# A change to a kernel

A Trainium2 kernel in Tile for eight cores. Each change is traced through the code before it is run; then its result is given, and at the end why.

## The inputs

From the reference program:

~~~python
kernel_name = 'mk_decoder_postln_d1_seqx_r8_4e7def'
~~~

The reference program's inputs, by name, type and shape, before any split over the cores:

~~~text
x: bfloat16 [128, 64, 128]
ctx_1024: bfloat16 [128, 64, 128]
L0_attn_Wq: bfloat16 [128, 128]
L0_attn_bq: bfloat16 [128]
L0_attn_Wk: bfloat16 [128, 128]
L0_attn_bk: bfloat16 [128]
L0_attn_Wv: bfloat16 [128, 128]
L0_attn_bv: bfloat16 [128]
L0_attn_Wg: bfloat16 [128, 128]
L0_attn_bg: bfloat16 [128]
L0_attn_Wo: bfloat16 [128, 128]
L0_attn_bo: bfloat16 [128]
L0_attn_gamma: bfloat16 [128]
L0_attn_beta: bfloat16 [128]
L0_xattn_wq_w: bfloat16 [128, 128]
L0_xattn_wq_b: bfloat16 [128]
L0_xattn_wk_w: bfloat16 [128, 128]
L0_xattn_wk_b: bfloat16 [128]
L0_xattn_wv_w: bfloat16 [128, 128]
L0_xattn_wv_b: bfloat16 [128]
L0_xattn_wo_w: bfloat16 [128, 128]
L0_xattn_wo_b: bfloat16 [128]
L0_ffn_w_qkv: bfloat16 [128, 384]
L0_ffn_w_o: bfloat16 [128, 128]
L0_ffn_g1: bfloat16 [128]
L0_ffn_b1: bfloat16 [128]
L0_ffn_wg: bfloat16 [128, 8]
L0_ffn_w1: bfloat16 [8, 128, 512]
L0_ffn_bb1: bfloat16 [8, 512]
L0_ffn_w2: bfloat16 [8, 512, 128]
L0_ffn_bb2: bfloat16 [8, 128]
L0_ffn_g2: bfloat16 [128]
L0_ffn_b2: bfloat16 [128]
~~~

## The kernel

This version passes the check below.

~~~python
import contextlib
import math
import ml_dtypes
import numpy as np
from concourse import mybir
BF = mybir.dt.bfloat16
F32 = mybir.dt.float32
ACTF = mybir.ActivationFunctionType
ALU = mybir.AluOpType
AX = mybir.AxisListType
NT = 1024
RS8 = 1.0 / math.sqrt(8.0)
ET_ = mybir.EngineType
MANUAL = None
NS = 4
W = NT // NS
NB = 16 // NS
NTI = 8 // NS
NG = 4 // NS
OFFS = [0, 4, 8, 12]
LNEXP = "natural_log_exp_and_others"
GELU = "gelu_apprx_tanh_and_others"
def input_shard_spec():
    ax = ("core_a", "core_b", "hbm")
    return {"x": (ax, None, None), "ctx_1024": (ax, None, None)}
def tables():
    p = np.arange(128)
    q = np.arange(64)
    ident = np.eye(128)
    cen = np.eye(128) - 1.0 / 128
    ones = np.full((128, 128), 1.0 / 128)
    cmask = (q[None, :] >= (p % 64)[:, None]).astype(np.float64)
    d = q[None, :] - (p % 64)[:, None]
    ret = np.where(d >= 0, np.power(0.99, np.maximum(d, 0)) * RS8, 0.0)
    cb = np.concatenate([ident, cen, ones, cmask, ret], axis=1).astype(ml_dtypes.bfloat16)
    pm = ((p[:, None] % 32) // 16 == np.arange(2)[None, :]).astype(np.float64)
    par = ((p[:, None] % 16) // 8 == np.arange(2)[None, :]).astype(np.float64)
    d = q[None, :] - (p % 64)[:, None]
    ret = np.where(d >= 0, np.power(0.99, np.maximum(d, 0)) * RS8, 0.0)
    eps = np.full((128, 1), 1e-5)
    cf = np.concatenate([pm, par, ret, eps], axis=1).astype(np.float32)
    return cb, cf
def kernel(tc, ins, outs):
    nc = tc.nc
    cb_np, cf_np = tables()
    cb_d = nc.inline_tensor(cb_np, name="cb_tab")
    cf_d = nc.inline_tensor(cf_np, name="cf_tab")
    V, S, T, G, SP = nc.vector, nc.scalar, nc.tensor, nc.gpsimd, nc.sync
    with (
        tc.sbuf_pool(name="const", bufs=1) as cp,
        tc.sbuf_pool(name="act", bufs=1) as ap_,
        tc.sbuf_pool(name="work", bufs=2) as wp,
    ):
        def after(inst, earlier):
            for e in earlier:
                tc.add_manual_dep(inst, e.name, mybir.DependencyInfo(mybir.DependencyClass.NoSync, mybir.DependencyReason.DATA), reason="order")
        acts = []
        def table(name):
            i = S.preload_act_table_set(name)
            after(getattr(i, "ins", i), acts)
            acts.clear()
            return getattr(i, "ins", i)
        def actq(**kw):
            i = S.activation(**kw)
            acts.append(getattr(i, "ins", i))
            return acts[-1]
        S.preload_act_table_set("sigmoid_and_others")
        xin = ap_.tile([128, 8, 128], BF, name="xin")
        cin = ap_.tile([128, 8, 128], BF, name="cin")
        cb = cp.tile([128, cb_np.shape[1]], BF, name="cb")
        cf = cp.tile([128, cf_np.shape[1]], F32, name="cf")
        xv = ins["x"].rearrange("b s d -> (b s) d").rearrange("(t p) d -> p t d", p=128)
        cv = ins["ctx_1024"].rearrange("b s d -> (b s) d").rearrange("(t p) d -> p t d", p=128)
        def wload(eng, key, shape=None, src=None, name=None):
            a = ins[key]
            t = cp.tile(shape or list(a.shape), BF, name=name or key)
            eng.dma_start(out=t[:], in_=src if src is not None else a[:, :])
            return t
        vec1 = ["L0_attn_bg", "L0_attn_bk", "L0_attn_bq", "L0_attn_gamma", "L0_attn_beta", "L0_attn_bo"]
        vec2 = ["L0_xattn_wq_b", "L0_xattn_wk_b", "L0_xattn_wv_b", "L0_xattn_wo_b", "L0_ffn_g1", "L0_ffn_b1"]
        rows1 = cp.tile([32, 128], BF, name="rows1")
        rows2 = cp.tile([32, 128], BF, name="rows2")
        SP.dma_start(out=xin[:, 0:4, :], in_=xv[:, 0:4, :])
        S.dma_start(out=cb[:], in_=cb_d[:, :])
        SP.dma_start(out=xin[:, 4:8, :], in_=xv[:, 4:8, :])
        wk = wload(S, "L0_attn_Wk")
        wq = wload(SP, "L0_attn_Wq")
        S.dma_start(out=cf[:], in_=cf_d[:, :])
        wv = wload(SP, "L0_attn_Wv")
        wg = wload(S, "L0_attn_Wg")
        for i, v in enumerate(vec1):
            G.dma_start(out=rows1[i:i + 1, :], in_=ins[v].rearrange("(o d) -> o d", o=1))
        bvb = cp.tile([128, 128], BF, name="bvb")
        S.dma_start(out=bvb[:], in_=ins["L0_attn_bv"][:].partition_broadcast(128))
        x_wk = wload(SP, "L0_xattn_wk_w")
        x_wv = wload(SP, "L0_xattn_wv_w")
        SP.dma_start(out=cin[:], in_=cv)
        wo = wload(SP, "L0_attn_Wo")
        x_wq = wload(SP, "L0_xattn_wq_w")
        x_wo = wload(SP, "L0_xattn_wo_w")
        for i, v in enumerate(vec2):
            G.dma_start(out=rows2[i:i + 1, :], in_=ins[v].rearrange("(o d) -> o d", o=1))
        f_qkv = wload(SP, "L0_ffn_w_qkv")
        f_wo = wload(SP, "L0_ffn_w_o")
        f_wg = wload(SP, "L0_ffn_wg")
        f_bb2 = wload(SP, "L0_ffn_bb2")
        f_bb1 = wload(SP, "L0_ffn_bb1")
        w1 = wload(SP, "L0_ffn_w1", [128, 8, 512], ins["L0_ffn_w1"].rearrange("e d f -> d e f"))
        w2 = wload(SP, "L0_ffn_w2", [128, 8, 4, 128], ins["L0_ffn_w2"].rearrange("e (p c) d -> p e c d", c=4))
        g2b = cp.tile([128, 128], BF, name="g2b")
        b2b = cp.tile([128, 128], BF, name="b2b")
        for t, k in ((g2b, "L0_ffn_g2"), (b2b, "L0_ffn_b2")):
            SP.dma_start(out=t[:], in_=ins[k][:].partition_broadcast(128))
        ID = cb[:, 0:128]
        CEN = cb[:, 128:256]
        ONE = cb[:, 256:384]
        MSK = cb[:, 384:448]
        RETB = cb[:, 448:512]
        PAR = [cf[:, 2 + j:3 + j] for j in range(2)]
        RET = cf[:, 4:68]
        EPS = cf[:, 68:69]
        vx1 = ap_.tile([128, 16, 8, 32], BF, name="vx1")
        vx2 = ap_.tile([128, 16, 8, 18], BF, name="vx2")
        vx3 = ap_.tile([128, 16, 8, 18], BF, name="vx3")
        V.memset(vx1[:], 0.0)
        for v in (vx2, vx3):
            V.memset(v[:], 0.0)
            for h2 in range(2):
                G.memset(v[64 * h2:64 * h2 + 64, :, :, 9 * h2 + 8:9 * h2 + 9], 1.0)
        mhalf = cp.tile([128, 8], F32, name="mhalf")
        V.memset(mhalf[:], -0.5)
        psum = tc.psum_pool(name="psA", bufs=3)
        pp = psum.__enter__()
        def mi(n=512, dt=F32):
            return pp.tile([128, n], dt, name="mi", tag="mi", bufs=2)
        def zct(st):
            return pp.tile([128, W], F32, name="zc", tag="zc", bufs=2)[:]
        def sc():
            return pp.tile([128, 1024], F32, name="sc", tag="sc", bufs=2)
        def big(name):
            return ap_.tile([128, NT], BF, name=name)
        xT, cT, qT, oT, x1T, x2T, gT, nT, hT = [
            big(n) for n in ("xT", "cT", "qT", "oT", "x1T", "x2T", "gT", "nT", "hT")]
        qm = ap_.tile([128, 2, NT], BF, name="qm")
        kp, k2p = [ap_.tile([128, 16, 2, 64], BF, name=n) for n in ("kp", "k2p")]
        pT = ap_.tile([128, 4, 4, 4, 2, 64], BF, name="pT")
        osb = ap_.tile([128, 8, 128], BF, name="osb")
        rall = ap_.tile([128, 8, 32], F32, name="rall")
        cols1 = cp.tile([128, 32], F32, name="cols1")
        cols2 = cp.tile([128, 32], F32, name="cols2")
        colsb = cp.tile([128, 2, 32], BF, name="colsb")
        mb = cp.tile([128, 2], F32, name="mb")
        bb1c = cp.tile([128, 4, 8], F32, name="bb1c")
        pmw = cp.tile([128, 2, W], BF, name="pmw")
        V.tensor_copy(out=pmw[:], in_=cf[:, 0:2].unsqueeze(2).to_broadcast([128, 2, W]))
        cbias = cp.tile([128, 2], F32, name="cbias")
        woc = cp.tile([128, 128], BF, name="woc")
        fwoc = cp.tile([128, 128], BF, name="fwoc")
        xw = {n: cp.tile([128, 128], BF, name="xw" + n) for n in "qkvo"}
        def col(v):
            if v in vec1:
                i = vec1.index(v)
                return cols1[:, i:i + 1]
            i = vec2.index(v)
            return cols2[:, i:i + 1]
        def colb(v):
            if v in vec1:
                i = vec1.index(v)
                return colsb[:, 0, i:i + 1]
            i = vec2.index(v)
            return colsb[:, 1, i:i + 1]
        def hs(st):
            return slice(st * W, st * W + W)
        def h5(hf):
            return slice(hf * 512, hf * 512 + 512)
        def transpose_in(src, dst, st, ev):
            pt = mi(1024, BF)
            for t in range(NTI):
                T.transpose(pt[:, t * 128:(t + 1) * 128], src[:, st * NTI + t, :], ID)
            ev(dst[:, hs(st)], pt[:, 0:W])
        def vcopy(o, i):
            V.tensor_copy(out=o, in_=i)
        def scopy(o, i):
            S.activation(out=o, in_=i, func=ACTF.Copy)
        def proj(lhsT, rhsT, st):
            pt = mi()
            T.matmul(pt[:, 0:W], lhsT=lhsT, rhs=rhsT[:, hs(st)], start=True, stop=True)
            return pt[:, 0:W]
        def vadd(dst, pt, st, bias):
            if bias is None:
                V.tensor_copy(out=dst[:, hs(st)], in_=pt)
            else:
                V.tensor_scalar(out=dst[:, hs(st)], in0=pt, scalar1=bias, scalar2=None, op0=ALU.add)
        def kpar(dst, pt, st, bias, dve=False):
            o = dst[:, st * NB:st * NB + NB, :, :]
            pv = pt.rearrange("p (b k) -> p b k", b=NB)
            if bias is None:
                S.activation(out=o[:, :, 0, :], in_=pv, func=ACTF.Copy, scale=PAR[0])
                V.tensor_scalar(out=o[:, :, 1, :], in0=pv, scalar1=PAR[1], scalar2=None, op0=ALU.mult)
            elif dve:
                for h2 in range(2):
                    V.tensor_scalar(out=o[:, :, h2, :], in0=pv, scalar1=bias[0], scalar2=PAR[h2], op0=ALU.add, op1=ALU.mult)
            else:
                S.activation(out=o[:, :, 0, :], in_=pv, func=ACTF.Identity, scale=PAR[0], bias=bias[1])
                V.tensor_scalar(out=o[:, :, 1, :], in0=pv, scalar1=bias[0], scalar2=PAR[1], op0=ALU.add, op1=ALU.mult)
        def qmask(st):
            V.tensor_tensor(out=qm[:, :, hs(st)], in0=qT[:, hs(st)].unsqueeze(1).to_broadcast([128, 2, W]), in1=pmw[:], op=ALU.mult)
        def vproj(srcT, wvt, st, g4, bias=None):
            pt = mi()
            pv = pt[:, 0:256].rearrange("p (b a e) -> p b a e", b=4, e=8)
            wr = wvt.rearrange("p (a h e) -> p a h e", h=2, e=8)
            for h2 in range(2):
                o = pv[64 * h2:64 * h2 + 64]
                if bias is not None:
                    br = bias.rearrange("p (a h e) -> p a h e", h=2, e=8)
                    T.matmul(o, lhsT=ONE[:, 0:64], rhs=br[:, :, h2, :].unsqueeze(1).to_broadcast([128, 4, 8, 8]),
                             start=True, stop=False, tile_position=(0, 64 * h2))
                for bi in range(4):
                    b = g4 * 4 + bi
                    T.matmul(o[:, bi], lhsT=srcT[:, b * 64:b * 64 + 64], rhs=wr[:, :, h2, :],
                             start=bias is None, stop=bias is None or bi == 3, tile_position=(0, 64 * h2))
            return pv
        def vevac(pv, vx, g4, w, engs):
            for h2 in range(2):
                r = slice(64 * h2, 64 * h2 + 64)
                engs[h2](vx[r, g4 * 4:g4 * 4 + 4, :, h2 * w:h2 * w + 8], pv[r])
        def groups(st):
            return range(st * NG, st * NG + NG)
        def scores(kp_, g4, gp):
            pt = sc()
            for bi in range(4):
                b = g4 * 4 + bi
                for gi in range(2):
                    g = 2 * gp + gi
                    r = slice(32 * g, 32 * g + 32)
                    T.matmul(pt[:, gi * 512 + bi * 128:gi * 512 + (bi + 1) * 128], lhsT=kp_[r, b, :, :],
                             rhs=qm[r, :, b * 64:b * 64 + 64], start=True, stop=True, tile_position=(32 * g, 0))
            return pt[:].rearrange("p (x q) -> p x q", q=64)
        def pdst(g4, gp):
            return pT[:, g4, 2 * gp:2 * gp + 2].rearrange("p g b j q -> p (g b j) q")
        def mask(m, n):
            return m.unsqueeze(1).to_broadcast([128, n, 64])
        def plhs(b, pr_):
            return pT[:, b // 4, pr_ // 2, b % 4, pr_ % 2, :]
        def ln_tail(zc, bias, dst, st):
            sq = wp.tile([128, W], BF, name=f"sq{st}")
            if bias is None:
                S.activation(out=sq[:], in_=zc, func=ACTF.Square)
            else:
                S.activation(out=sq[:], in_=zc, func=ACTF.Square, bias=bias)
            yield
            pv = mi()
            T.matmul(pv[:, 0:W], lhsT=ONE, rhs=sq[:], start=True, stop=True)
            lnv = wp.tile([128, W], F32, name=f"lnv{st}")
            S.activation(out=lnv[:], in_=pv[:, 0:W], func=ACTF.Ln, bias=EPS)
            yield
            rs = wp.tile([128, W], F32, name=f"rs{st}")
            actq(out=rs[:], in_=lnv[:], func=ACTF.Exp, scale=-0.5)
            yield
            if bias is None:
                V.tensor_tensor(out=dst[:, hs(st)], in0=zc, in1=rs[:], op=ALU.mult)
            else:
                V.scalar_tensor_tensor(out=dst[:, hs(st)], in0=zc, scalar=bias, in1=rs[:], op0=ALU.add, op1=ALU.mult)
            yield
        def prep1():
            pr = mi(1024, BF)
            T.transpose(pr[:, 0:len(vec1)], rows1[0:len(vec1), :], ID[0:len(vec1), 0:len(vec1)])
            V.tensor_copy(out=cols1[:, 0:len(vec1)], in_=pr[:, 0:len(vec1)])
            V.tensor_copy(out=colsb[:, 0, 0:len(vec1)], in_=pr[:, 0:len(vec1)])
            V.tensor_scalar(out=mb[:, 0:1], in0=col("L0_attn_bk"), scalar1=PAR[0], scalar2=None, op0=ALU.mult)
        def prep_k():
            for nm, src in (("k", x_wk), ("v", x_wv)):
                pt = mi()
                T.matmul(pt[:, 0:128], lhsT=src[:], rhs=ID, start=True, stop=True)
                S.activation(out=xw[nm][:], in_=pt[:, 0:128], func=ACTF.Copy)
            pr = mi(1024, BF)
            T.transpose(pr[:, 0:len(vec2)], rows2[0:len(vec2), :], ID[0:len(vec2), 0:len(vec2)])
            V.tensor_copy(out=cols2[:, 0:len(vec2)], in_=pr[:, 0:len(vec2)])
            V.tensor_copy(out=colsb[:, 1, 0:len(vec2)], in_=pr[:, 0:len(vec2)])
            V.tensor_scalar(out=mb[:, 1:2], in0=col("L0_xattn_wk_b"), scalar1=PAR[0], scalar2=None, op0=ALU.mult)
        def center(src, dst):
            sm = cp.tile([128, 1], F32, name="sm", tag="sm", bufs=2)
            V.tensor_reduce(out=sm[:], in_=src[:], axis=AX.X, op=ALU.add)
            V.tensor_scalar(out=sm[:], in0=sm[:], scalar1=1.0 / 128, scalar2=None, op0=ALU.mult)
            V.tensor_scalar(out=dst[:], in0=src[:], scalar1=sm[:], scalar2=None, op0=ALU.subtract)
        def prep_o():
            center(wo, woc)
            pt = mi()
            T.matmul(pt[:, 0:1], lhsT=CEN, rhs=colb("L0_attn_bo"), start=True, stop=True)
            V.tensor_copy(out=cbias[:, 0:1], in_=pt[:, 0:1])
        def prep_q():
            pt = mi()
            T.matmul(pt[:, 0:128], lhsT=x_wq[:], rhs=ID, start=True, stop=True)
            S.activation(out=xw["q"][:], in_=pt[:, 0:128], func=ACTF.Copy)
            pt = mi()
            T.matmul(pt[:, 0:128], lhsT=x_wo[:], rhs=CEN, start=True, stop=True)
            S.activation(out=xw["o"][:], in_=pt[:, 0:128], func=ACTF.Copy)
            pt = mi()
            T.matmul(pt[:, 0:1], lhsT=CEN, rhs=colb("L0_xattn_wo_b"), start=True, stop=False)
            T.matmul(pt[:, 0:1], lhsT=xw["o"][:], rhs=colb("L0_xattn_wv_b"), start=False, stop=True)
            V.tensor_copy(out=cbias[:, 1:2], in_=pt[:, 0:1])
        def prep_f():
            center(f_wo, fwoc)
            pr = mi(1024, BF)
            for c in range(4):
                T.transpose(pr[:, c * 8:c * 8 + 8], f_bb1[0:8, c::4], ID[0:8, 0:8])
            V.tensor_copy(out=bb1c[:], in_=pr[:, 0:32].rearrange("p (c e) -> p c e", c=4))
        def stage_gate(st):
            pt = proj(wg[:], xT, st)
            actq(out=gT[:, hs(st)], in_=pt, func=ACTF.Sigmoid, bias=col("L0_attn_bg"))
        def ctx_kv(st):
            transpose_in(cin, cT, st, vcopy)
            kpar(k2p, proj(xw["k"][:], cT, st), st, (col("L0_xattn_wk_b"), mb[:, 1:2]))
            yield
            for g4 in groups(st):
                vevac(vproj(cT, xw["v"][:], st, g4), vx2, g4, 9, (scopy, vcopy))
                yield
        def softmax_pv(vx, st, rbase):
            for tp in range(NTI // 2):
                po = mi()
                pov = po[:, 0:288].rearrange("p (t a w) -> p t a w", t=2, a=8)
                for ti in range(2):
                    t = st * NTI + tp * 2 + ti
                    for bb in range(2):
                        b = 2 * t + bb
                        for pr_ in range(8):
                            T.matmul(pov[64 * bb:64 * bb + 64, ti, pr_, :], lhsT=plhs(b, pr_),
                                     rhs=vx[:, b, pr_, :], start=True, stop=True, tile_position=(0, 64 * bb))
                pw = po[:, 0:288].rearrange("p (x w) -> p x w", w=9)
                t0 = st * NTI + tp * 2
                r = rall[:, rbase + t0 // 2, :]
                V.reciprocal(out=r, in_=pw[:, :, 8])
                V.tensor_tensor(out=osb[:, t0:t0 + 2, :].rearrange("p t (h e) -> p (t h) e", e=8),
                                in0=pw[:, :, 0:8], in1=r.unsqueeze(2).to_broadcast([128, 32, 8]), op=ALU.mult)
                yield
            pt = mi(1024, BF)
            for ti in range(NTI):
                T.transpose(pt[:, ti * 128:(ti + 1) * 128], osb[:, st * NTI + ti, :], ID)
            V.tensor_copy(out=oT[:, hs(st)], in_=pt[:, 0:W])
            yield
        def attn_softmax(kp_, vx, st, rbase, causal):
            for g4 in groups(st):
                for gp in range(2):
                    pt = scores(kp_, g4, gp)
                    o = pdst(g4, gp)
                    S.activation(out=o, in_=pt, func=ACTF.Exp, scale=RS8)
                    if causal and gp == 0:
                        G.tensor_tensor(out=o[:, 0:8], in0=o[:, 0:8], in1=mask(MSK, 8), op=ALU.mult)
                        V.tensor_tensor(out=o[:, 8:16], in0=o[:, 8:16], in1=mask(MSK, 8), op=ALU.mult)
                    elif causal:
                        V.tensor_tensor(out=o, in0=o, in1=mask(MSK, 16), op=ALU.mult)
                    yield
            yield from softmax_pv(vx, st, rbase)
        def stream(st):
            kpar(kp, proj(wk[:], xT, st), st, (col("L0_attn_bk"), mb[:, 0:1]), dve=st == 0)
            vadd(qT, proj(wq[:], xT, st), st, col("L0_attn_bq"))
            yield
            qmask(st)
            for g4 in groups(st):
                vevac(vproj(xT, wv[:], st, g4, bvb[:]), vx1, g4, 8, (scopy, scopy))
            yield
            for g4 in groups(st):
                for gp in range(2):
                    pt = scores(kp, g4, gp)
                    o = pdst(g4, gp)
                    if gp == 0:
                        tmp = wp.tile([128, 16, 64], BF, name=f"sraw{st}")
                        S.activation(out=tmp[:], in_=pt, func=ACTF.Copy)
                        G.tensor_tensor(out=o[:, 0:8], in0=tmp[:, 0:8], in1=mask(RETB, 8), op=ALU.mult)
                        V.tensor_tensor(out=o[:, 8:16], in0=tmp[:, 8:16], in1=mask(RETB, 8), op=ALU.mult)
                    else:
                        V.tensor_tensor(out=o, in0=pt, in1=mask(RET, 16), op=ALU.mult)
                    yield
            po = mi()
            vf = vx1[:].rearrange("p b (a r) w -> p b a (r w)", r=2)
            for bi in range(NB):
                b = st * NB + bi
                for par in range(2):
                    for a in range(4):
                        T.matmul(po[32 * a:32 * a + 32, bi * 64:bi * 64 + 64], lhsT=vf[:, b, a, 16 * par:16 * par + 32],
                                 rhs=plhs(b, 2 * a + par), start=(par == 0), stop=(par == 1),
                                 tile_position=(0, 32 * a))
            S.activation(out=oT[:, hs(st)], in_=po[:, 0:W], func=ACTF.Copy)
            yield
            zc = zct(st)
            T.matmul(zc, lhsT=CEN, rhs=oT[:, hs(st)], start=True, stop=True)
            yield from ln_tail(zc, None, nT, st)
            V.tensor_scalar(out=nT[:, hs(st)], in0=nT[:, hs(st)], scalar1=col("L0_attn_gamma"), scalar2=col("L0_attn_beta"),
                            op0=ALU.mult, op1=ALU.add)
            V.tensor_tensor(out=nT[:, hs(st)], in0=nT[:, hs(st)], in1=gT[:, hs(st)], op=ALU.mult)
            zc = zct(st)
            T.matmul(zc, lhsT=CEN, rhs=xT[:, hs(st)], start=True, stop=False)
            T.matmul(zc, lhsT=woc[:], rhs=nT[:, hs(st)], start=False, stop=True)
            yield
            yield from ln_tail(zc, cbias[:, 0:1], x1T, st)
            vadd(qT, proj(xw["q"][:], x1T, st), st, col("L0_xattn_wq_b"))
            qmask(st)
            yield
            yield from attn_softmax(k2p, vx2, st, 0, False)
            zc = zct(st)
            T.matmul(zc, lhsT=CEN, rhs=x1T[:, hs(st)], start=True, stop=False)
            T.matmul(zc, lhsT=xw["o"][:], rhs=oT[:, hs(st)], start=False, stop=True)
            yield
            yield from ln_tail(zc, cbias[:, 1:2], x2T, st)
            kpar(kp, proj(f_qkv[:, 128:256], x2T, st), st, None)
            vadd(qT, proj(f_qkv[:, 0:128], x2T, st), st, None)
            yield
            qmask(st)
            for g4 in groups(st):
                vevac(vproj(x2T, f_qkv[:, 256:384], st, g4), vx3, g4, 9, (scopy, vcopy))
            yield
            yield from attn_softmax(kp, vx3, st, 4, True)
            zc = zct(st)
            T.matmul(zc, lhsT=CEN, rhs=x2T[:, hs(st)], start=True, stop=False)
            T.matmul(zc, lhsT=fwoc[:], rhs=oT[:, hs(st)], start=False, stop=True)
            yield
            yield from ln_tail(zc, None, nT, st)
            V.tensor_scalar(out=hT[:, hs(st)], in0=nT[:, hs(st)], scalar1=col("L0_ffn_g1"), scalar2=col("L0_ffn_b1"),
                            op0=ALU.mult, op1=ALU.add)
            yield
        wr_ = ap_.tile([128, 8, 8], F32, name="wr")
        wT = ap_.tile([8, 8, 128], BF, name="wT")
        GR = [(0, 4), (4, 2), (6, 2)]
        def tcols(t8):
            t0, n = next(g for g in GR if g[0] <= t8 < g[0] + g[1])
            return slice(t0 * 128 + t8 - t0, (t0 + n) * 128, n)
        def router(st):
            pl = px.tile([128, 512], F32, name="pl", tag="px")
            plv = pl[:, 0:32].rearrange("p (t e) -> p t e", e=8)
            for t in range(4):
                T.matmul(plv[:, t, :], lhsT=hT[:, tcols(st * 4 + t)], rhs=f_wg[:], start=True, stop=True)
            lg = wp.tile([128, 4, 8], F32, name="lg")
            ex = wp.tile([128, 4, 8], F32, name="ex")
            mk = wp.tile([128, 4, 8], F32, name="mk")
            s8 = wp.tile([128, 4, 8], F32, name="s8")
            wrb = wp.tile([128, 4, 8], BF, name="wrb")
            sm = wp.tile([128, 4], F32, name="smr")
            s2 = wp.tile([128, 4], F32, name="s2r")
            bc = [128, 4, 8]
            V.tensor_copy(out=lg[:], in_=plv)
            for t in range(4):
                V.max(out=s8[:, t, :], in_=lg[:, t, :])
            V.tensor_tensor(out=mk[:], in0=lg[:], in1=s8[:, :, 1:2].to_broadcast(bc), op=ALU.is_ge)
            V.tensor_tensor(out=ex[:], in0=lg[:], in1=s8[:, :, 0:1].to_broadcast(bc), op=ALU.is_ge)
            V.tensor_tensor(out=sm[:], in0=s8[:, :, 0], in1=s8[:, :, 1], op=ALU.subtract)
            after(actq(out=sm[:], in_=sm[:], func=ACTF.Tanh, scale=0.5), [tg])
            yield
            V.tensor_scalar(out=s2[:], in0=sm[:], scalar1=-0.5, scalar2=0.5, op0=ALU.mult, op1=ALU.add)
            V.tensor_tensor(out=mk[:], in0=mk[:], in1=s2[:].unsqueeze(2).to_broadcast(bc), op=ALU.mult)
            V.tensor_tensor(out=ex[:], in0=ex[:], in1=sm[:].unsqueeze(2).to_broadcast(bc), op=ALU.mult)
            w = wr_[:, st * 4:st * 4 + 4, :]
            V.tensor_tensor(out=w, in0=mk[:], in1=ex[:], op=ALU.add)
            V.tensor_copy(out=wrb[:], in_=w)
            pw8 = px.tile([128, 1024], BF, name="pw8", tag="px")
            for t in range(4):
                T.transpose(pw8[0:8, t * 128:(t + 1) * 128], wrb[:, t, :], ID)
            V.tensor_copy(out=wT[:, st * 4:st * 4 + 4, :], in_=pw8[0:8, 0:512].rearrange("p (t n) -> p t n", t=4))
            yield
        transpose_in(xin, xT, 0, vcopy)
        prep1()
        first = stream(0)
        next(first)
        transpose_in(xin, xT, 1, vcopy)
        stage_gate(0)
        transpose_in(xin, xT, 2, scopy)
        transpose_in(xin, xT, 3, scopy)
        for st in range(1, NS):
            stage_gate(st)
        table(LNEXP)
        def side():
            for _ in range(2 if NS == 4 else 6):
                yield
            prep_k()
            yield
            prep_o()
            yield
            yield from ctx_kv(0)
            prep_q()
            yield
            for st in range(1, NS):
                yield from ctx_kv(st)
            prep_f()
            yield
        gens = [(first if st == 0 else stream(st), OFFS[st]) for st in range(NS)] + [(side(), 0)]
        step = 0
        live = list(gens)
        with (tc.manual_schedule(engines=MANUAL) if MANUAL else contextlib.nullcontext()):
            while live:
                for item in list(live):
                    if step >= item[1] and next(item[0], "end") == "end":
                        live.remove(item)
                step += 1
        psum.__exit__(None, None, None)
        acc = ap_.tile([128, 8, 128], F32, name="acc")
        xb = ap_.tile([128, 8, 128], BF, name="xb")
        fin = ap_.tile([128, 8, 128], BF, name="fin")
        u = ap_.tile([128, 8, 128], F32, name="u")
        every = [ap_.tile([128, 8, n * 128], BF, name=f"every{i}") for i, (_, n) in enumerate(GR)]
        orow = outs[0].rearrange("b s d -> (b s) d").rearrange("(r n) d -> r n d", r=8)
        with (
            tc.psum_pool(name="psM", bufs=2, reuse_waits="tile") as pm,
            tc.psum_pool(name="psY", bufs=3, reuse_waits="tile") as py_,
            tc.psum_pool(name="psX", bufs=1, reuse_waits="tile") as px,
        ):
            tg = table(GELU)
            def base(st):
                pb = px.tile([128, 512], F32, name="pb", tag="px")
                for ti in range(4):
                    o = pb[:, ti * 128:(ti + 1) * 128]
                    T.matmul(o, lhsT=hT[:, tcols(st * 4 + ti)], rhs=ID, start=True, stop=False)
                    T.matmul(o, lhsT=wT[:, st * 4 + ti, :], rhs=f_bb2[:], start=False, stop=True)
                V.tensor_copy(out=acc[:, st * 4:st * 4 + 4, :], in_=pb[:].rearrange("p (t d) -> p t d", t=4))
            def xbase(st):
                pt = px.tile([128, 1024], BF, name="ptx", tag="px")
                for t in range(4):
                    T.transpose(pt[:, t * 128:(t + 1) * 128], x2T[:, tcols(st * 4 + t)], ID)
                V.tensor_tensor(out=xb[:, st * 4:st * 4 + 4, :], in0=pt[:, 0:512].rearrange("p (t d) -> p t d", t=4),
                                in1=b2b[:].unsqueeze(1).to_broadcast([128, 4, 128]), op=ALU.add)
            def mm1(e, c, lo, hi, h1):
                pt = pm.tile([128, 1024], F32, name="pm", tag="pm")
                for x in range(lo, hi, 512):
                    y = min(x + 512, hi)
                    T.matmul(pt[:, x - lo:y - lo], lhsT=w1[:, e, c::4], rhs=hT[:, x:y], start=True, stop=True)
                actq(out=h1[:, c, lo:hi], in_=pt[:, 0:hi - lo], func=ACTF.Gelu_apprx_tanh, bias=bb1c[:, c, e:e + 1])
                if e == 0:
                    after(acts[-1], [tg])
            def mm2(e, t8, h1, pyt, k):
                o = pyt[:, k * 128:(k + 1) * 128]
                for c in range(4):
                    T.matmul(o, lhsT=h1[:, c, tcols(t8)], rhs=w2[:, e, c, :], start=(c == 0), stop=(c == 3))
            def comb(e, t8, pyt, k):
                V.scalar_tensor_tensor(out=acc[:, t8, :], in0=pyt[:, k * 128:(k + 1) * 128], scalar=wr_[:, t8, e:e + 1],
                                       in1=acc[:, t8, :], op0=ALU.mult, op1=ALU.add)
            def pytile():
                return py_.tile([128, 512], F32, name="py", tag="py")
            st6 = ap_.tile([128, 8, 6], F32, name="st6")
            mv = ap_.tile([128, 2, 8, 2], F32, name="mv")
            rs = ap_.tile([128, 2, 8], F32, name="rs2")
            def stats(src, i, tl):
                for t in tl:
                    V.bn_stats(out=st6[:, t, :], in_=src[:, t, :])
                for t in tl:
                    V.bn_aggr(out=mv[:, i, t, :], in_=st6[:, t, :])
            def rstd(i, tl, act):
                sl = slice(tl[0], tl[-1] + 1)
                if act:
                    after(actq(out=rs[:, i, sl], in_=mv[:, i, sl, 1], func=ACTF.Ln, bias=EPS), [tl_])
                    S.activation(out=rs[:, i, sl], in_=rs[:, i, sl], func=ACTF.Exp, scale=-0.5)
                else:
                    G.tensor_scalar(out=rs[:, i, sl], in0=mv[:, i, sl, 1], scalar1=1e-5, scalar2=None, op0=ALU.add)
                    G.tensor_tensor(out=rs[:, i, sl], in0=rs[:, i, sl], in1=mhalf[:, sl], op=ALU.pow)
            def final(tl, act):
                stats(acc, 0, tl)
                rstd(0, tl, act)
                for t in tl:
                    V.scalar_tensor_tensor(out=u[:, t, :], in0=acc[:, t, :], scalar=mv[:, 0, t, 0:1], in1=g2b[:],
                                           op0=ALU.subtract, op1=ALU.mult)
                yield
                for t in tl:
                    V.scalar_tensor_tensor(out=u[:, t, :], in0=u[:, t, :], scalar=rs[:, 0, t:t + 1], in1=xb[:, t, :],
                                           op0=ALU.mult, op1=ALU.add)
                stats(u, 1, tl)
                rstd(1, tl, act)
                yield
                for t in tl:
                    V.tensor_scalar(out=fin[:, t, :], in0=u[:, t, :], scalar1=mv[:, 1, t, 0:1], scalar2=rs[:, 1, t:t + 1],
                                    op0=ALU.subtract, op1=ALU.mult)
                yield
            def send(g):
                t0, n = GR[g]
                ev = every[g]
                with tc.collective(replica_groups=[list(range(8))], shared_outs=[ev[:]], sems=1) as cc:
                    (recv,) = cc.sems
                    cc.remote_dma_broadcast_einops(ev[:], fin[:, t0:t0 + n, :].rearrange("p t d -> p (t d)"),
                                                   remote_sem=recv, repeat="R p f -> S p R f")
                    cc.wait_inc(recv, 16, acquire=[ev[:]])
                ov = orow[:, t0 * 128:(t0 + n) * 128, :].rearrange("r (p t) d -> p r (t d)", p=128)
                for i in range(2):
                    SP.dma_start(out=ov[:, i * 4:i * 4 + 4], in_=ev[:, i * 4:i * 4 + 4, :])
            units = [(e, 0, 1024) for e in range(6)] + [(6, 0, 512), (7, 0, 512), (6, 512, 1024), (7, 512, 768), (7, 768, 1024)]
            todo = []
            bg = []
            def pairs(e, lo, hi, h1):
                for t in range(lo // 128, hi // 128, 2):
                    yield e, t, h1
            def second(item):
                e, t, h1 = item
                pyt = py_.tile([128, 256], F32, name="py", tag="py")
                for k in range(2):
                    mm2(e, t + k, h1, pyt, k)
                for k in range(2):
                    comb(e, t + k, pyt, k)
            def background():
                for item in list(bg):
                    if next(item, "end") == "end":
                        bg.remove(item)
            def finish(g, act):
                t0, n = GR[g]
                yield from final(list(range(t0, t0 + n)), act)
                send(g)
                yield
            for ui, (e, lo, hi) in enumerate(units):
                h1 = wp.tile([128, 4, 1024], BF, name="h1", tag="h1", bufs=3)
                k = -(-len(todo) // 4)
                for c in range(4):
                    mm1(e, c, lo, hi, h1)
                    if ui == 0 and c == 2:
                        for hf in range(2):
                            for _ in router(hf):
                                pass
                            base(hf)
                    for item in todo[:k]:
                        second(item)
                    todo = todo[k:]
                    if ui == 8 and c == 1:
                        bg.append(finish(0, False))
                    background()
                todo = list(pairs(e, lo, hi, h1))
                if ui == 1:
                    xbase(0)
                    xbase(1)
            tl_ = table(LNEXP)
            for item in todo:
                second(item)
            bg.append(finish(1, True))
            bg.append(finish(2, True))
            while bg:
                background()
~~~

## The check

Each version is built for the chip and then run in the instruction-level simulator with its race detector on. The run must end, and the outputs must be finite and agree with the reference within bounds. A version can fail by a data race, a semaphore race, a deadlock, NaN or inf, wrong values, a read of memory that it has not written, or a refusal by the build. The simulator fills memory that was never written with NaN and refuses most reads of bytes that still belong to an earlier tile. Tile gives a tile its slot at its first write; tiles of one tag take their slots in the order in which the code first writes them, while other ready work may be reordered; a deadlock over slots is found when the kernel is built. The race detector takes semaphore waits and drains, with what follows from them, as order. Queue order serves between TensorE's matmuls and transposes, except in the row-tile case below; on another engine it does not order a compute instruction's write after an earlier compute instruction's read, whatever the distance. It also counts as data races, when nothing orders them, two engines on one PSUM bank and 32-partition quadrant, reads included; two matmuls from different row tiles of one tiling mode into one bank and quadrant; and two Pool instructions in which different Q7 cores both read or both write the same 16 partitions, the cores being counted from each operand's start partition. A wait on an engine's compute instruction covers its earlier compute instructions. Most reads of SBUF or PSUM bytes last written under another tensor's name are refused, padding included.

## Change 1, to the kernel above

~~~diff
--- before.py
+++ after.py
@@ -13,6 +13,8 @@
 ET_ = mybir.EngineType
 MANUAL = None
 NS = 4
+GSETS = [(0, 1, 2), (3,)]
+L1ACT = (0, 1)
 W = NT // NS
 NB = 16 // NS
 NTI = 8 // NS
@@ -30,9 +32,7 @@
     cen = np.eye(128) - 1.0 / 128
     ones = np.full((128, 128), 1.0 / 128)
     cmask = (q[None, :] >= (p % 64)[:, None]).astype(np.float64)
-    d = q[None, :] - (p % 64)[:, None]
-    ret = np.where(d >= 0, np.power(0.99, np.maximum(d, 0)) * RS8, 0.0)
-    cb = np.concatenate([ident, cen, ones, cmask, ret], axis=1).astype(ml_dtypes.bfloat16)
+    cb = np.concatenate([ident, cen, ones, cmask], axis=1).astype(ml_dtypes.bfloat16)
     pm = ((p[:, None] % 32) // 16 == np.arange(2)[None, :]).astype(np.float64)
     par = ((p[:, None] % 16) // 8 == np.arange(2)[None, :]).astype(np.float64)
     d = q[None, :] - (p % 64)[:, None]
@@ -115,7 +115,6 @@
         CEN = cb[:, 128:256]
         ONE = cb[:, 256:384]
         MSK = cb[:, 384:448]
-        RETB = cb[:, 448:512]
         PAR = [cf[:, 2 + j:3 + j] for j in range(2)]
         RET = cf[:, 4:68]
         EPS = cf[:, 68:69]
@@ -132,11 +131,12 @@
         psum = tc.psum_pool(name="psA", bufs=3)
         pp = psum.__enter__()
         def mi(n=512, dt=F32):
-            return pp.tile([128, n], dt, name="mi", tag="mi", bufs=2)
+            return pp.tile([128, n], dt, name="mi", tag="mi", bufs=3)
+        zcall = pp.tile([128, NT], F32, name="zcall", tag="zcall", bufs=1)
         def zct(st):
-            return pp.tile([128, W], F32, name="zc", tag="zc", bufs=2)[:]
+            return zcall[:, st * W:(st + 1) * W]
         def sc():
-            return pp.tile([128, 1024], F32, name="sc", tag="sc", bufs=2)
+            return pp.tile([128, 512], F32, name="sc", tag="sc", bufs=3)
         def big(name):
             return ap_.tile([128, NT], BF, name=name)
         xT, cT, qT, oT, x1T, x2T, gT, nT, hT = [
@@ -226,20 +226,17 @@
                 engs[h2](vx[r, g4 * 4:g4 * 4 + 4, :, h2 * w:h2 * w + 8], pv[r])
         def groups(st):
             return range(st * NG, st * NG + NG)
-        def scores(kp_, g4, gp):
-            pt = sc()
+        def scores(kp_, g4, gs):
+            pts = [sc() for _ in gs]
             for bi in range(4):
                 b = g4 * 4 + bi
-                for gi in range(2):
-                    g = 2 * gp + gi
+                for pt, g in zip(pts, gs):
                     r = slice(32 * g, 32 * g + 32)
-                    T.matmul(pt[:, gi * 512 + bi * 128:gi * 512 + (bi + 1) * 128], lhsT=kp_[r, b, :, :],
-                             rhs=qm[r, :, b * 64:b * 64 + 64], start=True, stop=True, tile_position=(32 * g, 0))
-            return pt[:].rearrange("p (x q) -> p x q", q=64)
-        def pdst(g4, gp):
-            return pT[:, g4, 2 * gp:2 * gp + 2].rearrange("p g b j q -> p (g b j) q")
-        def mask(m, n):
-            return m.unsqueeze(1).to_broadcast([128, n, 64])
+                    T.matmul(pt[:, bi * 128:(bi + 1) * 128], lhsT=kp_[r, b, :, :], rhs=qm[r, :, b * 64:b * 64 + 64],
+                             start=True, stop=True, tile_position=(32 * g, 0))
+            return [(g, pt[:].rearrange("p (x q) -> p x q", q=64)) for pt, g in zip(pts, gs)]
+        def pdst(g4, g):
+            return pT[:, g4, g].rearrange("p b j q -> p (b j) q")
         def plhs(b, pr_):
             return pT[:, b // 4, pr_ // 2, b % 4, pr_ % 2, :]
         def ln_tail(zc, bias, dst, st):
@@ -340,16 +337,13 @@
             yield
         def attn_softmax(kp_, vx, st, rbase, causal):
             for g4 in groups(st):
-                for gp in range(2):
-                    pt = scores(kp_, g4, gp)
-                    o = pdst(g4, gp)
-                    S.activation(out=o, in_=pt, func=ACTF.Exp, scale=RS8)
-                    if causal and gp == 0:
-                        G.tensor_tensor(out=o[:, 0:8], in0=o[:, 0:8], in1=mask(MSK, 8), op=ALU.mult)
-                        V.tensor_tensor(out=o[:, 8:16], in0=o[:, 8:16], in1=mask(MSK, 8), op=ALU.mult)
-                    elif causal:
-                        V.tensor_tensor(out=o, in0=o, in1=mask(MSK, 16), op=ALU.mult)
-                    yield
+                for gs in GSETS:
+                    for g, pt in scores(kp_, g4, gs):
+                        o = pdst(g4, g)
+                        S.activation(out=o, in_=pt, func=ACTF.Exp, scale=RS8)
+                        if causal:
+                            (G if g == 0 else V).tensor_tensor(out=o, in0=o, in1=MSK.unsqueeze(1).to_broadcast([128, 8, 64]), op=ALU.mult)
+                        yield
             yield from softmax_pv(vx, st, rbase)
         def stream(st):
             kpar(kp, proj(wk[:], xT, st), st, (col("L0_attn_bk"), mb[:, 0:1]), dve=st == 0)
@@ -360,17 +354,17 @@
                 vevac(vproj(xT, wv[:], st, g4, bvb[:]), vx1, g4, 8, (scopy, scopy))
             yield
             for g4 in groups(st):
-                for gp in range(2):
-                    pt = scores(kp, g4, gp)
-                    o = pdst(g4, gp)
-                    if gp == 0:
-                        tmp = wp.tile([128, 16, 64], BF, name=f"sraw{st}")
-                        S.activation(out=tmp[:], in_=pt, func=ACTF.Copy)
-                        G.tensor_tensor(out=o[:, 0:8], in0=tmp[:, 0:8], in1=mask(RETB, 8), op=ALU.mult)
-                        V.tensor_tensor(out=o[:, 8:16], in0=tmp[:, 8:16], in1=mask(RETB, 8), op=ALU.mult)
-                    else:
-                        V.tensor_tensor(out=o, in0=pt, in1=mask(RET, 16), op=ALU.mult)
-                    yield
+                for gs in GSETS:
+                    for g, pt in scores(kp, g4, gs):
+                        o = pdst(g4, g)
+                        mk = RET.unsqueeze(1).to_broadcast([128, 8, 64])
+                        if g in L1ACT:
+                            tmp = wp.tile([128, 8, 64], BF, name=f"sraw{st}")
+                            S.activation(out=tmp[:], in_=pt, func=ACTF.Copy)
+                            G.tensor_tensor(out=o, in0=tmp[:], in1=mk, op=ALU.mult)
+                        else:
+                            V.tensor_tensor(out=o, in0=pt, in1=mk, op=ALU.mult)
+                        yield
             po = mi()
             vf = vx1[:].rearrange("p b (a r) w -> p b a (r w)", r=2)
             for bi in range(NB):
~~~

### Trace

1. The diff, hunk by hunk.
- New constants `GSETS = [(0, 1, 2), (3,)]` and `L1ACT = (0, 1)`.
- `tables()` drops the bf16 `ret` block, so `cb` is 448 columns wide, and `RETB` goes.
- Pool `psA`: `mi` goes to 3 buffers; `zc` (2 buffers) becomes one tile `zcall` [128,1024] F32, sliced per stream; `sc` becomes [128,512] F32 with 3 buffers.
- `scores` takes a set of groups with one `sc` tile each, and `pdst(g4, g)` addresses one group. `mask` goes.
- `attn_softmax` and the first attention in `stream` loop over `GSETS`, yield once per group, and give Pool or VectorE a whole group.

2. Tables. 128·3+64 = 448, and `MSK = cb[:, 384:448]` is the last block. Does anything still use `RETB` or `mask`? Both score loops were rewritten, to `RET.unsqueeze(1)` and `MSK.unsqueeze(1)`. `cf` still builds `ret` from the second `d`, at columns 4..67, and `RET = cf[:, 4:68]`. Nothing dangles.

3. PSUM space. `mi` is 512 F32 or 1024 BF, which is 2 KiB either way: 3 banks. `zcall` is 4 KiB: 2 banks. `sc` is 2 KiB: 3 banks. The total is 8 banks of 8, an exact fit. After `psum.__exit__` the next pools take 4+3+1 = 8, as before.

4. Shapes. `pdst` gives `pT[:, g4, g]`, [128,4,2,64] flattened to [128,8,64]. The score tile's 512 columns rearrange to 8×64. One matmul has `kp_[r, b, :, :]` with 128 columns and `qm[r, :, b*64:...]` with 2×64 = 128 moving columns, landing at `bi*128`; bi=3 ends at 512. `plhs` reads group `pr_ // 2`, block `b % 4`, half `pr_ % 2`, which are the indices written. All four groups are covered by 0,1,2 then 3, so no part of `pT` is left unwritten.

5. Row tiles. For gs=(0,1,2) the matmuls interleave row tiles 0, 32 and 64. Do two write one bank? `pts = [sc() for _ in gs]` gives each its own 2 KiB tile, hence its own bank. On reuse, group 3 may take group 0's old slot, a different row tile. The new first write waits for the old tile's release, which follows its reader, which waited for the old matmuls. That chain goes through semaphores, so queue order alone is not relied on.

6. Slots when generators interleave. A stream now writes three tiles in one step and reads them over three steps, so another stream may ask for slots before the readers are written in the code. Local steps of a stream: scores at 2–5, 17–20 and 30–33. Stream 0 runs one ahead because of `next(first)`; streams 1, 2, 3 start at 4, 8, 12. In global steps, first attention: stream 0 at 1–4, stream 1 at 6–9, stream 2 at 10–13, stream 3 at 14–17. Cross attention of stream 0 is at 16–19, and its causal attention is at 29–32, when stream 3 is in cross attention.

7. Step 16: stream 3 has tiles A0, A1 read, and A2 read later in the same step, after stream 0's calls. Stream 0's third tile waits for A2. A2's reader is `V.tensor_tensor(out=o, in0=pt, ...)`, which needs only A2's matmuls, `RET`, and `pT[:,3,2]`. None comes behind stream 0's blocked matmul, so the scheduler can issue it.

8. Step 29: stream 0 writes B0–B2 and reads B0; stream 3 writes C0–C2. C1 waits for B1's Exp (written at step 30), C2 for B2's (step 31). Those Exps depend on B's matmuls, earlier in the slot order. There is no cycle. Is reading late in the code beyond a blocked write workable for the scheduler at all? The old `zc` tag answers: with two score steps per attention, streams 2 and 3 held `zc` from global step 17, and stream 0 asked for a third at step 18 with two buffers, before either last read was written. That built.

9. `zcall` bank sharing. Columns st·256: streams 0 and 1 share one bank, 2 and 3 the other. Accumulation: stream 0 does `start=True, stop=False` with `CEN`, then `start=False` with `woc`, at global step 10; stream 1's first `zc` matmul, also `start=True`, is at global step 11. By the Trainium skill's PSUM page, a `first_mm` clears the bits of the whole bank on the written quadrants. If stream 1's matmul came between stream 0's two, the second would overwrite, giving wrong values.

10. Can it come between? Stream 0's second matmul waits for `nT` from VectorE, so stream 1's could be ready first. Both are accesses to one tensor and one bank; Tile's dependencies there are at bank level, with two TensorE instructions kept in queue order. The two matmuls of each group are adjacent in the code with no `yield` between, so code order never opens two groups in a bank. A `first_mm` after the group has closed clears bits and not data, so stream 0's finished values survive for Square and the final multiply. This closes on the bank-level order.

11. Engine collisions in that bank: ScalarE Square of one stream, VectorE's multiply of the other, TensorE writes. All are in one tensor `zcall`, so the bank tracker serializes any pair of engines, reads included. Edges follow code order, so they cost time and form no cycle among themselves. Each half is written before it is read: `zc` matmuls cover all 256 columns.

12. Pool operands. `G.tensor_tensor(out=o, in0=tmp[:], in1=mk)` reads bf16 and F32 from SBUF and writes bf16; no PSUM operand reaches Pool, as the g≥2 path reads PSUM on VectorE with only one PSUM input. In the causal path Pool multiplies `o` in SBUF. These `tensor_tensor` operands all start at partition 0, so in them Q7 core k stays on its own 16 partitions. `sraw{st}` has two slots for groups 0 and 1, each freed by the Pool read through a semaphore.

13. Preparation against the new pace. `side()` writes `prep_o` at step 3, `ctx_kv(0)` at 4–5, `prep_q` at 6, `ctx_kv(3)` at 11–12, `prep_f` at 13. Stream 0 reads `woc` at 10, `xw["q"]` at 15, `k2p` at 16. Every write precedes its read in the code, with more distance than before.

14. Precision: retention is now applied in F32 for all groups, slightly better than bf16 `RETB`. SBUF use shrinks.

15. Weighing: the riskiest access is stream 1's `start=True` into stream 0's `zcall` bank. It is closed by adjacent matmul pairs and bank-level ordering. The late `sc` readers come next, closed by the lack of any dependence of theirs on the blocked writes. The forecast is a pass.

Verdict before the run: it passes the check (chance of passing: 82 in 100).

### Result

The version passed the check.

## Why change 1 passed

A near version deadlocked:

~~~text
concourse.bass_interp.DeadlockException: Deadlock detected!
Tile zc_635 (needed by I-636, InstMatmult from kernel.py::386) is waiting for a slot of tag 'zc' (without tag= or offset=, a tile's tag is its name) of pool 'psA' (bufs=1); all of that tag's slots are held by zc_632.
If the tiles on a line above must be live at the same time, raise bufs= for their tag or give some of them another tag.
Core 0, ins I-638, InstActivation from kernel.py::248 deadlocked waiting for instruction I-636, InstMatmult from kernel.py::386 to complete in instruction I-638
[cut]
~~~

From that version to this one (the hunks that bear on the fault; 6 others are left out):

~~~diff
--- before.py
+++ after.py
@@ -134,8 +133,9 @@
         def mi(n=512, dt=F32):
             return pp.tile([128, n], dt, name="mi", tag="mi", bufs=3)
+        zcall = pp.tile([128, NT], F32, name="zcall", tag="zcall", bufs=1)
         def zct(st):
-            return pp.tile([128, W], F32, name="zc", tag="zc", bufs=1)[:]
+            return zcall[:, st * W:(st + 1) * W]
         def sc():
-            return pp.tile([128, 1024], F32, name="sc", tag="sc", bufs=2)
+            return pp.tile([128, 512], F32, name="sc", tag="sc", bufs=3)
         def big(name):
             return ap_.tile([128, NT], BF, name=name)
~~~

The deciding rule is given with the check: tiles of one tag are first written in code order. Tile in turn frees a slot only after the last access to its tile. The easiest place to break was `zct`.

In the near version it is `pp.tile([128, W], F32, name="zc", tag="zc", bufs=1)[:]`. Counting yields there, stream 1 writes its second `zc` (the `woc` pair) at global step 13, and stream 2 writes its first directly after it. The ids fit: a pair after `zc_632`, one matmul I-636 after `zc_635`, then Square I-638. The streams are likely these; the message names none.

Stream 1 frees its slot only after its `ln_tail`, whose `pv = mi()` comes at step 15. Stream 2's `pv` comes at step 14, because its Square stands in the same step as its matmul. So stream 1's `pv` must wait, in `mi` order, for stream 2's, which needs I-638, I-636 and the slot of `zc_632`. That is a cycle. The message prints the I-638, I-636, `zc_632` links; the `mi` link is read from the code.

`zcall[:, st * W:(st + 1) * W]` is one tile, so no stream waits for another's `zc` slot. Streams sharing a bank are kept apart by bank-level dependencies between engines, by queue order between matmuls, and by `start=True`/`start=False` pairs with no `yield` between.

On a chip. No chip run of this version is shown, and a pass in the simulator leaves that open.

The trace in hindsight. Steps 9 to 11 decided it: they move the risk from slots to two banks shared by streams and close it on adjacent pairs and bank-level order. Steps 7 and 8 close the late `sc` readers, and their step counts (16, 29, and 17/18 for the old `zc`) recount correctly.

Step 8 leans on "That built" without the reason: the third `zc` was harmless because both holders' `pv` tiles (steps 18 and 19) precede stream 0's (step 20). The trace never set `mi` order against another tag, which is what the near version breaks on. The pass settles for the simulator the doubts about the exact 8 banks and the shared `zcall` banks.

To carry over. When interleaved generators share PSUM tags and a tag's buffers or lifetimes change, list the code order of first writes in every tag used before a tile's last read: when all of a tag's slots are held by tiles whose release needs a later tile of a second tag, they deadlock with a waiter whose own tile of that second tag comes first in the code and needs the slot it waits for.
